# A change to a kernel

A Trainium2 kernel in raw Bass. Each change is traced through the code before it is run; then its result is given, and at the end why.

## The inputs

From the reference program:

~~~python
kernel_name = 'mk_xattn_seq_d4_seqx_r8_687a22'
~~~

The reference program's inputs, by name, type and shape:

~~~text
x: float32 [4, 256, 256]
ctx_2048: float32 [4, 64, 256]
mask_BxS2_ik0: int32 [4, 64]
mask_BxS2_bf1: bool [4, 64]
L0_xattn_q_w: float32 [256, 256]
L0_xattn_q_b: float32 [256]
L0_xattn_kv_w: float32 [256, 512]
L0_xattn_kv_b: float32 [512]
L0_xattn_out_w: float32 [256, 256]
L0_xattn_out_b: float32 [256]
L0_xattn_postnorm_w: float32 [256]
L0_xattn_mlp_w1: float32 [256, 1024]
L0_xattn_mlp_b1: float32 [1024]
L0_xattn_mlp_w2: float32 [1024, 256]
L0_xattn_mlp_b2: float32 [256]
L1_xattn_ln1_scale: float32 [256]
L1_xattn_ln1_offset: float32 [256]
L1_xattn_wq1: float32 [256, 2048]
L1_xattn_bq1: float32 [2048]
L1_xattn_wk1: float32 [256, 2048]
L1_xattn_bk1: float32 [2048]
L1_xattn_wv1: float32 [256, 2048]
L1_xattn_bv1: float32 [2048]
L1_xattn_wo1: float32 [2048, 256]
L1_xattn_bo1: float32 [256]
L1_xattn_bias_k1: float32 [1, 1, 16, 128]
L1_xattn_bias_v1: float32 [1, 1, 16, 128]
L1_xattn_ln2_scale: float32 [256]
L1_xattn_ln2_offset: float32 [256]
L1_xattn_wq2: float32 [256, 2048]
L1_xattn_bq2: float32 [2048]
L1_xattn_wk2: float32 [256, 2048]
L1_xattn_bk2: float32 [2048]
L1_xattn_wv2: float32 [256, 2048]
L1_xattn_bv2: float32 [2048]
L1_xattn_wo2: float32 [2048, 256]
L1_xattn_bo2: float32 [256]
L1_xattn_bias_k2: float32 [1, 1, 16, 128]
L1_xattn_bias_v2: float32 [1, 1, 16, 128]
L1_xattn_ln_mlp_scale: float32 [256]
L1_xattn_ln_mlp_offset: float32 [256]
L1_xattn_w_fc1: float32 [256, 1024]
L1_xattn_b_fc1: float32 [1024]
L1_xattn_w_fc2: float32 [1024, 256]
L1_xattn_b_fc2: float32 [256]
L2_xattn_ln1_w: float32 [256]
L2_xattn_ln1_b: float32 [256]
L2_xattn_q_w: float32 [256, 256]
L2_xattn_q_b: float32 [256]
L2_xattn_k_w: float32 [256, 256]
L2_xattn_k_b: float32 [256]
L2_xattn_v_w: float32 [256, 256]
L2_xattn_v_b: float32 [256]
L2_xattn_cproj_w: float32 [256, 256]
L2_xattn_cproj_b: float32 [256]
L2_xattn_ln2_w: float32 [256]
L2_xattn_ln2_b: float32 [256]
L2_xattn_fc_w: float32 [256, 1024]
L2_xattn_fc_b: float32 [1024]
L2_xattn_proj_w: float32 [1024, 256]
L2_xattn_proj_b: float32 [256]
L3_xattn_ln1_scale: float32 [256]
L3_xattn_ln1_offset: float32 [256]
L3_xattn_wq1: float32 [256, 2048]
L3_xattn_bq1: float32 [2048]
L3_xattn_wk1: float32 [256, 2048]
L3_xattn_bk1: float32 [2048]
L3_xattn_wv1: float32 [256, 2048]
L3_xattn_bv1: float32 [2048]
L3_xattn_wo1: float32 [2048, 256]
L3_xattn_bo1: float32 [256]
L3_xattn_bias_k1: float32 [1, 1, 16, 128]
L3_xattn_bias_v1: float32 [1, 1, 16, 128]
L3_xattn_ln2_scale: float32 [256]
L3_xattn_ln2_offset: float32 [256]
L3_xattn_wq2: float32 [256, 2048]
L3_xattn_bq2: float32 [2048]
L3_xattn_wk2: float32 [256, 2048]
L3_xattn_bk2: float32 [2048]
L3_xattn_wv2: float32 [256, 2048]
L3_xattn_bv2: float32 [2048]
L3_xattn_wo2: float32 [2048, 256]
L3_xattn_bo2: float32 [256]
L3_xattn_bias_k2: float32 [1, 1, 16, 128]
L3_xattn_bias_v2: float32 [1, 1, 16, 128]
L3_xattn_ln_mlp_scale: float32 [256]
L3_xattn_ln_mlp_offset: float32 [256]
L3_xattn_w_fc1: float32 [256, 1024]
L3_xattn_b_fc1: float32 [1024]
L3_xattn_w_fc2: float32 [1024, 256]
L3_xattn_b_fc2: float32 [256]
~~~

## The kernel

This version passes the check below. Parts that the changes do not touch are left out, as marked.

~~~python
import numpy as np
from contextlib import ExitStack
import concourse.bass as bass
from concourse import mybir
F32 = mybir.dt.float32
F32R = mybir.dt.float32r
I32 = mybir.dt.int32
U8 = mybir.dt.uint8
ACT = mybir.ActivationFunctionType
ALU = mybir.AluOpType
AX = mybir.AxisListType
P = 128
D = 256
DH = D // P
B = 4
S = 256
C = 64
TOK = B * S
TILES = TOK // P
H = 16
PAIRS = H // 2
HD = 16
HK = 128
F = 1024
FT = F // P
KEYS0 = S + C
VO = HD + 1
MASKED = -1.0e30
WIDTH = 4 * D + 1
RING = 4
WO = 3 * D + 1
VT0 = 5
ATTN = [("L1", 1), ("L1", 2), ("L3", 1), ("L3", 2)]
COLS = {}
def _col(name, n):
    COLS[name] = (sum(w for _, w in COLS.values()), n)
# ... lines 37 to 57 left out
NCOLS = sum(w for _, w in COLS.values())
ROWS = ["L0_out_b", "L0_mlp_b2", "L1_b_fc2", "L2_cproj_b", "L2_proj_b", "L3_b_fc2"]
UPDATES = [("L0", TILES), ("M0", B), ("T0", TILES), ("T1", TILES), ("M1", B),
           ("L2", TILES), ("M2", B), ("T2", TILES), ("T3", TILES), ("M3", B)]
def rows_before(phase):
    n = 0
    for name, k in UPDATES:
        if name == phase:
            return n
        n += k
    return n
def norms_before(phase):
    n = 0
    for name, k in UPDATES[1:]:
        if name == phase:
            return n
        n += k
    return n
def build(nc, t):
    ctx = ExitStack()
    with ctx:
        def sb(name, shape, dt=F32):
            return ctx.enter_context(nc.sbuf_tensor(name, shape, dt))
        def sem(name):
            return ctx.enter_context(nc.semaphore(name))
# ... lines 83 to 86 left out
        ident = sb("ident", [P, P])
        ones = sb("ones", [P, P])
        e16q = sb("e16q", [1, P])
        qb0 = sb("qb0", [P, DH])
# ... lines 91 to 95 left out
        def overlay(name, shape, dt):
            with nc.sbuf_tensor(name, shape, dt) as tile:
                return tile
        arena_r = overlay("arena_r", [P, 16384], F32R)
        arena = sb("arena", [P, 16384])
        A = arena[:, 0:8192].rearrange("p (d g r s k) -> p d g r s k", d=DH, g=2, r=PAIRS, s=4)
        VW = arena[:, 8192:16384].rearrange("p (b r n) -> p b r n", b=B, r=PAIRS)
# ... lines 103 to 107 left out
        ow0 = arena[:, 11264:11776].rearrange("p (d n) -> p d n", d=DH)
        prob0 = arena[:, 11776:11776 + 4 * 2 * KEYS0].rearrange("p (k n) -> p k n", k=4)
        x0 = arena[:, 14336:16384].rearrange("p (t n) -> p t n", t=TILES)
        HL = sb("HL", [P, DH, 2, KEYS0 + S], F32R)
        first_r = overlay("first_r", [P, 2 * 4 * KEYS0], F32R)
        K0 = first_r[:, :].rearrange("p (m j n) -> p m j n", m=2, j=4)
        PN = H * C + H
        prob = sb("prob", [P, 2, PN])
        wq = sb("wq", [P, 2, 2, D], F32R)
        VT = sb("VT", [P, 2, B * C])
        u = sb("u", [P, 2, D])
        vpart = sb("vpart", [P, 2, D])
        KC = arena[:, 9728:13824].rearrange("p (m b n) -> p m b n", m=4, b=B)
        VC = arena[:, 13824:14912].rearrange("p (b r e c) -> p b r e c", b=B, r=PAIRS, e=2)
# ... lines 122 to 127 left out
        bo = sb("bo", [1, 4, D])
        first_q = overlay("first_q", [P, 2 * 4 * 2 * S], F32R)
        Q0 = first_q[:, :].rearrange("p (m j e n) -> p m j e n", m=2, j=4, e=2)
        ring = sb("ring", [P, RING, WIDTH])
        wp2 = ring[:, 0:2, 0:4 * D]
# ... lines 133 to 140 left out
        KT = split_a[:, 0:4 * B * C].rearrange("p (k c n) -> p k c n", k=2, c=2)
# ... lines 142 to 149 left out
        neg_half = sb("neg_half", [P, 2])
        sq = sb("sq", [P, D + 1])
        pT_all = sb("pT_all", [P, 4 * VT0 * P])
        pT = pT_all[:, 0:2 * 8 * P].rearrange("p (k c n) -> p k c n", k=2, c=8)
        pT0 = pT_all[:, :].rearrange("p (k c n) -> p k c n", k=4, c=VT0)
        mx = sb("mx", [P, 2, H])
        mx2 = sb("mx2", [P, 2, H])
        sm = sb("sm", [P, 2, H])
        rinv = sb("rinv", [P, 2, H])
        nb = sb("nb", [P, 2, 2])
        qT2 = arena[:, 4096:5120].rearrange("p (k m n) -> p k m n", k=2, m=4)
        on = arena[:, 5120:5632].rearrange("p (k n) -> p k n", k=2)
        oT = sb("oT", [P, 2, DH, P])
        hid = arena[:, 0:4096].rearrange("p (k f n) -> p k f n", k=2, f=FT)
        hidL = arena_r[:, 0:4096].rearrange("p (k f n) -> p k f n", k=2, f=FT)
        hidH = arena_r[:, 5632:9728].rearrange("p (k f n) -> p k f n", k=2, f=FT)
        ps = ctx.enter_context(nc.psum_tensor("ps", [P, 8, 512], F32))
        spare_k = nc.dram_tensor("spare_k", (B, 2, 2, P, KEYS0), F32).ap()
        spare_q = nc.dram_tensor("spare_q", (B, 2, 2, P, S), F32).ap()
        in_vec = sem("in_vec")
        in_vw0 = sem("in_vw0")
        in_kin = sem("in_kin")
        in_w0 = sem("in_w0")
        in_base = sem("in_base")
        in_w1 = sem("in_w1")
        in_w2 = sem("in_w2")
        in_ln = sem("in_ln")
        in_l2 = sem("in_l2")
        in_ring = [sem(f"in_ring{i}") for i in range(RING)]
        stored = sem("stored")
        pool_set = sem("pool_set")
        consts_ready = sem("consts_ready")
        mask_ready = sem("mask_ready")
        kvd_ready = sem("kvd_ready")
        xb_ready = sem("xb_ready")
        proj_ps = sem("proj_ps")
        proj_act = sem("proj_act")
        proj_dve = sem("proj_dve")
        s0_ps = sem("s0_ps")
        nb_ready = sem("nb_ready")
        p0_ready = sem("p0_ready")
        hl_out = [sem(f"hl_out{i}") for i in range(2)]
        in_k0 = [sem(f"in_k0_{i}") for i in range(2)]
        in_q0 = [sem(f"in_q0_{i}") for i in range(2)]
        q0_set = sem("q0_set")
        w0_scaled = sem("w0_scaled")
        base_ps = sem("base_ps")
        base_copied = sem("base_copied")
        hl_ready = sem("hl_ready")
        v0_ps = sem("v0_ps")
        v0_ready = sem("v0_ready")
        pv0_ps = sem("pv0_ps")
        o0_ready = sem("o0_ready")
        rinv0_ready = sem("rinv0_ready")
        w0_pool = sem("w0_pool")
        t0_ps = sem("t0_ps")
        pt0_ready = sem("pt0_ready")
        kv_ps = sem("kv_ps")
        k_ready = sem("k_ready")
        k_rest = sem("k_rest")
        v_ready = sem("v_ready")
        g_ready = sem("g_ready")
        u_ready = sem("u_ready")
        wq_ready = sem("wq_ready")
        vpart_ready = sem("vpart_ready")
        vacc_ready = sem("vacc_ready")
        crow_ps = sem("crow_ps")
        crow_ready = sem("crow_ready")
        a_ps = sem("a_ps")
        a_act = sem("a_act")
        vw_ps = sem("vw_ps")
        vw_act = sem("vw_act")
        vw_dve = sem("vw_dve")
        z_ready = sem("z_ready")
        zT_ps = sem("zT_ps")
        h_ready = sem("h_ready")
        s_ps = sem("s_ps")
        s_used = sem("s_used")
        s_half = sem("s_half")
        sub_half = sem("sub_half")
        e_half = sem("e_half")
        p_half = sem("p_half")
        e_ready = sem("e_ready")
        rinv_ready = sem("rinv_ready")
        p_ready = sem("p_ready")
        pT_ps = sem("pT_ps")
        pT_act = sem("pT_act")
        o_ps = sem("o_ps")
        rows_done = sem("rows_done")
        kc_step = sem("kc_step")
        kc_clear = sem("kc_clear")
# ... lines 241 to 260 left out
        def col(name, i=0, n=1):
            at = COLS[name][0] + i
            return cols[:, at:at + n]
        PASSES = ((0, 0), (0, 1), (1, 0))
        HALF = H // 2 * C
        def up_slot(l, b, f):
            if l == 2 and b == 0:
                bank, half = ((2, 4, 5, 6)[f // 2], f % 2)
            else:
                bank, half = f // 2, f % 2
            return ps[:, bank, half * 256:(half + 1) * 256]
        TURN_M = ((7, 7), (5, 5), (4, 2), (5, 5))
        def turn_bank(l, b):
            return TURN_M[l][b] if b < 2 else 4
        JOBS = [("kc", m) for m in range(4)] + [("vc", b) for b in range(B)]
        NJ = len(JOBS)
        def step0(n):
            quad, s = n // 4, n % 4
            return quad // 4, 2 * (quad % 4) + s % 2, s // 2
        def base0_out(t):
            bank = 7 - t if t < 4 else 7
            return ps[:, bank, 0:S] if t % 2 else ps[:, bank, 0:KEYS0]
        def v0_out(b, j):
            if j < 2:
                return ps[:, 7 if b else 3, 256 * j:256 * j + 256]
            return ps[:, 7 if b else 2, 0:P]
        block = ctx.enter_context(nc.Block())
        SEQ = (0, 1, 3, 4)
        @block.sync
        def _(sp):
            sp.dma_start(w0, t["w0"]).then_inc(in_base, 16)
            sp.dma_start(kinT[:, :, 0, :], t["kinT"][:, :, 0, :]).then_inc(in_base, 16)
            sp.dma_start(cols[:, :], t["cols"]).then_inc(in_vec, 16)
            sp.dma_start(mask_i[:, :], t["mask_i"]).then_inc(in_vec, 16)
            sp.dma_start(mask_u[:, :], t["mask_u"]).then_inc(in_vec, 16)
            sp.dma_start(bo[:, :, :], t["bo"]).then_inc(in_vec, 16)
            sp.dma_start(arena[:, 10752:11264].rearrange("p (d n) -> p d n", d=DH), t["vw0"]).then_inc(in_vw0, 16)
            def load_mlp(l):
                if l > 0:
                    sp.wait_ge(rows_done, rows_before(f"M{l - 1}") + B)
                sp.dma_start(w1[:, :, :], t["w1"][l]).then_inc(in_w1, 16)
                sp.dma_start(w2[:, :, :], t["w2"][l]).then_inc(in_w2, 16)
            def load_keys(a):
                if a >= 2:
                    sp.wait_ge(wq_ready, (a - 1) * H)
                sp.dma_start(lnb[:, a % 2, :, 0:D], t["lnb"][a]).then_inc(in_ln, 16)
                for h in range(H):
                    n = a * H + h
                    if n >= RING:
                        sp.wait_ge(vw_ps, n - RING + 1)
                        sp.wait_ge(vpart_ready, n - RING + 1)
                    sp.dma_start(ring[:, n % RING, :], t["heads"][a, h]).then_inc(in_ring[n % RING], 16)
            def spread0(b, m):
                q = 2 * b + m
                for w, (spare, at) in enumerate(((spare_k, slice(0, KEYS0)), (spare_q, slice(KEYS0, KEYS0 + S)))):
                    sp.wait_ge(hl_ready, 2 * q + w + 1)
                    sp.dma_start(spare[b, m].rearrange("c p n -> p c n"), HL[:, m, :, at].bitcast(F32))\
                        .then_inc(hl_out[w], 16)
                if b >= 1:
                    sp.wait_ge(s0_ps, 16 * (b - 1) + 8 * m + 8)
                if q == 0:
                    sp.wait_ge(mask_ready, 1)
                    sp.wait_ge(consts_ready, 1)
                sp.dma_start(K0[96:97, m, :, 0:C].bitcast(F32),
                             mask0[96:97, b * C:(b + 1) * C].bitcast(F32).unsqueeze(1).broadcast_to([1, 4, C]))\
                    .then_inc(in_k0[m], 16)
                sp.wait_ge(hl_out[0], 16 * (q + 1))
                for block, part in enumerate((0, 1, 0)):
                    sp.dma_start(K0[32 * block:32 * block + 32, m, :, :].bitcast(F32),
                                 spare_k[b, m, part].rearrange("(j q) n -> q j n", j=4)).then_inc(in_k0[m], 16)
                sp.wait_ge(hl_out[1], 16 * (q + 1))
                if q == 0:
                    sp.wait_ge(q0_set, 1)
                for block, part in enumerate((0, 0, 1)):
                    for e in range(2):
                        at = 32 * block + 16 * e
                        sp.dma_start(Q0[at:at + 16, m, :, e, :].bitcast(F32),
                                     spare_q[b, m, part].rearrange("(j e q) n -> e q j n", j=4, e=2)[e])\
                            .then_inc(in_q0[m], 16)
            spread0(0, 0)
            sp.dma_start(kinT[:, :, 1:B, :], t["kinT"][:, :, 1:B, :]).then_inc(in_kin, 16)
            spread0(0, 1)
            sp.dma_start(ctxT[:, :, :, :], t["ctxT"]).then_inc(in_w0, 16)
            sp.dma_start(ow0, t["ow0"]).then_inc(in_w0, 16)
            sp.dma_start(x[:, :, :], t["x"]).then_inc(in_w0, 16)
            sp.dma_start(brow[:, :, :], t["brow"]).then_inc(in_w0, 16)
            load_mlp(0)
            for b in range(1, B):
                spread0(b, 0)
                spread0(b, 1)
            sp.wait_ge(s0_ps, TILES * PAIRS)
            load_keys(0)
            load_mlp(1)
            load_keys(1)
            sp.wait_ge(vw_ps, 2 * H)
            sp.wait_ge(vpart_ready, 2 * H)
            sp.dma_start(wp2, t["wp2"]).then_inc(in_l2, 16)
            sp.dma_start(vw2, t["vw2"]).then_inc(in_l2, 16)
            sp.wait_ge(rows_done, rows_before("M1"))
            sp.dma_start(ctxD, t["ctxD"]).then_inc(in_l2, 16)
            load_mlp(2)
            sp.wait_ge(rows_done, rows_before("M2"))
            load_keys(2)
            load_mlp(3)
            load_keys(3)
            for b in range(B):
                sp.wait_ge(rows_done, rows_before("M3") + b + 1)
                sp.dma_start(t["out"][b], x[:, 2 * b:2 * b + 2, :]).then_inc(stored, 16)
            sp.wait_ge(stored, 16 * B)
        @block.gpsimd
        def _(pool):
            g = nc.gpsimd
            g.memset(ones[:, :], 1.0).then_inc(pool_set, 1)
            g.memset(V0, 0.0).then_inc(pool_set, 1)
            g.memset(ident[:, :], 0.0).then_inc(pool_set, 1)
            g.memset(e16q[:, :], 0.0).then_inc(pool_set, 1)
            pool.wait_ge(pool_set, 4)
            g.memset(K0[96:97, :, :, :].bitcast(F32), 0.0).then_inc(pool_set, 1)
            g.memset(Q0[96:97, :, :, :, :].bitcast(F32), 1.0).then_inc(pool_set, 1)
            pool.wait_ge(pool_set, 6)
            g.affine_select(out=ident[:, :], in_=ident[:, :], compare_op=ALU.not_equal, fill=1.0,
                            base=0, pattern=[[-1, P]], channel_multiplier=1).then_inc(pool_set, 1)
            g.memset(e16q[:, :].rearrange("p (q r) -> p q r", q=4)[:, :, HD:HD + 1], 1.0).then_inc(pool_set, 1)
            g.memset(lnb[:, :, 1, D:D + 1], 1.0).then_inc(pool_set, 1)
            pool.wait_ge(pool_set, 9)
            g.memset(neg_half[:, :], -0.5).then_inc(consts_ready, 1)
            pool.wait_ge(consts_ready, 1)
            def add_row(dst, n, name):
                g.tensor_tensor(dst[:, n, :], x[:, n, :], brow[:, ROWS.index(name), :], ALU.add).then_inc(xb_ready, 1)
            pool.wait_ge(in_vec, 64)
            def keys(a, heads):
                scale, shift = lnb[:, a % 2, 0, 0:D], lnb[:, a % 2, 1, 0:D]
                for h in heads:
                    n = a * H + h
                    k = n % 2
                    if h == 0:
                        pool.wait_ge(in_ln, 16 * (a + 1))
                        g.tensor_tensor(shift, shift, scale, ALU.subtract).then_inc(g_ready, 1)
                    pool.wait_ge(in_ring[n % RING], 16 * (n // RING + 1))
                    if n >= 2:
                        pool.wait_ge(wq_ready, n - 1)
                    g.tensor_tensor(u[:, k, :], ring[:, n % RING, 512:768], scale, ALU.mult).then_inc(u_ready, 1)
                    pool.wait_ge(vpart_ready, n + 1)
                    if h == 0:
                        if a > 0:
                            pool.wait_ge(crow_ps, a)
                        g.tensor_copy(vacc[:, :], vpart[:, k, :]).then_inc(vacc_ready, 1)
                    else:
                        pool.wait_ge(vacc_ready, n)
                        g.tensor_tensor(vacc[:, :], vacc[:, :], vpart[:, k, :], ALU.add).then_inc(vacc_ready, 1)
            def split_weights(l, j):
                c, high = j // 2, j % 2 == 0
                part = slice(c % 2 * 512, c % 2 * 512 + 512)
                two = slice(2 * (c - 4), 2 * (c - 4) + 2)
                w = w1[:, c // 2, part] if c < 4 else w2[:, two, :]
                wH = w1H[:, c // 2, part] if c < 4 else w2H[:, two, :]
                wL = w1L[:, c // 2, part] if c < 4 else w2L[:, two, :]
                if j == 0:
                    pool.wait_ge(in_w1, 16 * (l + 1))
                if j == 8:
                    pool.wait_ge(in_w2, 16 * (l + 1))
                if high:
                    g.tensor_copy(wH, w).then_inc(w_step, 1)
                else:
                    pool.wait_ge(w_step, 8 * l + c + 1)
                    g.tensor_tensor(wL, w, wH.bitcast(F32), ALU.subtract).then_inc(w_split, 1)
            def power(phase, i, width):
                n, k = norms_before(phase) + i, i % 2
                pool.wait_ge(var_ready, n + 1)
                g.tensor_tensor(rstd[:, k, 0:width], var[:, k, 0:width], neg_half[:, 0:width], ALU.pow)\
                    .then_inc(rstd_ready, 1)
            for n in range(TILES * PAIRS):
                pool.wait_ge(rinv0_ready, n + 1)
                w = prob0[:, n % 4, :].rearrange("p (e c) -> p e c", e=2)
                g.tensor_tensor(w, w, rinv[:, n % 2, 0:2].unsqueeze(2).broadcast_to([P, 2, KEYS0]), ALU.mult)\
                    .then_inc(w0_pool, 1)
                if n == 4:
                    pool.wait_ge(in_w0, 16 * 4)
                if 4 <= n < TILES + 4:
                    add_row(x0, n - 4, "L0_out_b")
# ... lines 441 to 444 left out
            def first_norms(a):
                power(f"T{a}", 0, 1)
                power(f"T{a}", 1, 1)
            def tokens(a):
                for n in range(TILES):
# ... lines 450 to 452 left out
                    if n == 0:
                        pool.wait_ge(crow_ready, a + 1)
                    pool.wait_ge(z_ready, SEQ[a] * TILES + n + 1)
                    g.tensor_tensor(x[:, n, :], x[:, n, :], crow[:, :], ALU.add).then_inc(xb_ready, 1)
                    pool.wait_ge(rinv_ready, 8 * a + n + 1)
                    pm = prob[:, k, 0:HALF].rearrange("p (h c) -> p h c", c=C)
                    g.tensor_tensor(pm, pm, rinv[:, k, 0:H // 2].unsqueeze(2).broadcast_to([P, H // 2, C]), ALU.mult)\
                        .then_inc(p_ready, 1)
                    if a % 2 == 1:
# ... lines 462 to 465 left out
            def mlp_rows(l, name):
                for b in range(B):
                    if b + 2 < B:
                        power(f"M{l}", b + 2, 2)
                    for n in (2 * b, 2 * b + 1):
                        if l > 0:
                            pool.wait_ge(zm_ready, l * B + b + 1)
                        add_row(x, n, name)
                    for pair in range(FT // 2):
                        two = slice(2 * pair, 2 * pair + 2)
                        pool.wait_ge(hid_ready, (l * B + b) * FT + 2 * pair + 2)
                        g.tensor_tensor(hidL[:, (b + 1) % 2, two, :], hid[:, (b + 1) % 2, two, :], hidH[:, b % 2, two, :].bitcast(F32),
                                        ALU.subtract).then_inc(hidL_ready, 1)
                    if l == 1 and b == 1:
                        pool.wait_ge(rows_done, rows_before("M1"))
                        g.memset(arena[:, 9728:14912], 0.0).then_inc(kc_step, 1)
                        pool.wait_ge(kc_step, 1)
                        g.memset(VC[0:C, :, :, 0, HD:VO], 1.0).then_inc(kc_clear, 1)
                        pool.wait_ge(kc_clear, 1)
                        g.memset(VC[C:P, :, :, 1, HD:VO], 1.0).then_inc(kc_clear, 1)
                        pool.wait_ge(kc_clear, 2)
            pool.wait_ge(xb_ready, TILES)
            mlp_rows(0, "L0_mlp_b2")
            keys(0, range(2))
# ... lines 490 to 499 left out
            for n in range(TILES):
                if n + 2 < TILES:
                    power("L2", n + 2, 1)
                pool.wait_ge(z_ready, 2 * TILES + n + 1)
                add_row(x, n, "L2_cproj_b")
                if n >= 4:
# ... lines 506 to 520 left out
        def _(pe):
# ... lines 522 to 536 left out
            def turn_m(l, b):
                n, k = l * B + b, b % 2
                pe.wait_ge(zm_ready, n + 1)
                if b >= 1:
                    pe.wait_ge(hm_ready, n)
                for d in range(DH):
                    for u in range(2):
                        at = d * 256 + u * P
                        last = nc.tensor.transpose(ps[:, turn_bank(l, b), at:at + P],
                                                   z[:, k, u, d * P:(d + 1) * P], ident[:, :])
                last.then_inc(zmT_ps, 1)
# ... lines 548 to 562 left out
                    last.then_inc(f1_ps, 1)
                    if f == FT // 2 - 1 and 1 <= b < B - 1:
                        turn_m(l, b + 1)
            def down(l, b):
                n, k = l * B + b, b % 2
                if b == 0:
                    pe.wait_ge(w_split, 8 * l + 8)
                else:
                    pe.wait_ge(rows_done, rows_before(f"M{l}") + b)
                for u in range(2):
                    at = slice(u * P, (u + 1) * P)
                    for f in range(FT):
                        if u == 0 and f % 2 == 0:
                            pe.wait_ge(hidL_ready, (n * FT + f) // 2 + 1)
                        o = ps[:, 5 + u, 0:D]
                        mm(o, hidH[:, k, f, at], w2H[:, f, :], start=(f == 0), stop=False)
                        mm(o, hidH[:, k, f, at], w2L[:, f, :], start=False, stop=False)
                        last = mm(o, hidL[:, 1 - k, f, at], w2H[:, f, :], start=False, stop=(f == FT - 1))
                last.then_inc(f2_ps, 1)
            def attend0():
                N = TILES * PAIRS
                def base(t):
                    b, m, w = t // 4, t // 2 % 2, t % 2
                    if t == 1:
                        pe.wait_ge(w0_scaled, 1)
                    for d in range(DH):
                        last = mm(base0_out(t), w0[:, w, d, m * P:(m + 1) * P], kinT[:, d, b, C * w:KEYS0],
                                  start=(d == 0), stop=(d == 1))
                    last.then_inc(base_ps, 1)
                def values_of(b, j):
                    o = v0_out(b, j)
                    if j < 2:
                        for v in range(2):
                            for d in range(DH):
                                at = C * j + v * P
                                last = mm(o[:, v * P:(v + 1) * P], kinT[:, d, b, at:at + P], vw0[:, d, :, j, :],
                                          start=(d == 0), stop=(d == 1))
                    else:
                        for d in range(DH):
                            mm(o[0:C, 0:P], kinT[:, d, b, S:KEYS0], vw0[:, d, :, 0, :], start=(d == 0), stop=(d == 1))
                            last = mm(o[C:P, 0:P], kinT[:, d, b, 0:C], vw0[:, d, :, 1, :], start=(d == 0), stop=(d == 1))
                    last.then_inc(v0_ps, 1)
                def scores(n):
                    b, r, u = step0(n)
                    m, j = r // 4, r % 4
                    if n % 8 == 0:
                        pe.wait_ge(in_k0[m], 64 * (b + 1))
                        pe.wait_ge(in_q0[m], 96 * (b + 1))
                    if n == 1:
                        pe.wait_ge(v0_ready, 3)
                    if n >= 2:
                        pe.wait_ge(p0_ready, n - 1)
                    for e in range(2):
                        last = mm(ps[:, 2 * (n % 2) + e, 0:KEYS0], Q0[0:97, m, j, e, u * P:(u + 1) * P],
                                  K0[0:97, m, j, :], start=True, stop=True)
                    last.then_inc(s0_ps, 1)
                def turn(n):
                    pe.wait_ge(w0_pool, n + 1)
                    if n == 0:
                        pe.wait_ge(hl_ready, 4)
                    else:
                        pe.wait_ge(pt0_ready, n)
                    for c in range(VT0):
                        last = nc.tensor.transpose(ps[:, 4 + c // 4, (c % 4) * P:(c % 4 + 1) * P],
                                                   prob0[:, n % 4, c * P:(c + 1) * P], ident[:, :])
                    last.then_inc(t0_ps, 1)
                def values(n):
                    pe.wait_ge(pt0_ready, n + 2)
                    if n % 16 == 0:
                        pe.wait_ge(v0_ready, 3 * (n // 16) + 3)
                    if n % 8 == 0 and n > 0:
                        pe.wait_ge(o0_ready, n // 8)
                    for c in range(VT0):
                        for i in (n, n + 1):
                            b, r, u = step0(i)
                            at = slice(32 * (r % 4), 32 * (r % 4) + 32)
                            last = mm(ps[at, 6, u * P:(u + 1) * P], V0[:, b, c, r, :], pT0[:, i % 4, c, :],
                                      start=(c == 0), stop=(c == VT0 - 1))
                    last.then_inc(pv0_ps, 1)
                def output(g):
                    if g == 0:
                        pe.wait_ge(in_w0, 16 * 4)
                    pe.wait_ge(o0_ready, 2 * (g // 2 + 1))
                    bank = 6 if g == TILES - 2 else 7
                    for d in range(DH):
                        last = mm(ps[:, bank, 256:512], oT0[:, g // 2 % 2, g % 2, d, :], ow0[:, d, :],
                                  start=(d == 0), stop=(d == 1))
                    last.then_inc(o_ps, 1)
                def aside(step, b):
                    more = b + 1 < B
                    t = 4 * (b + 1)
# ... lines 654 to 686 left out
                for j in range(3):
                    values_of(0, j)
                pe.wait_ge(consts_ready, 1)
                for i in range(N + 4):
                    if i < N:
# ... lines 692 to 723 left out
            def turn_z(tile, n, bank=7):
                k = tile % 2
                pe.wait_ge(z_ready, n + 1)
                if n >= 1:
                    pe.wait_ge(h_ready, n)
                for d in range(DH):
                    last = nc.tensor.transpose(ps[:, bank, d * P:(d + 1) * P], z[:, k, 0, d * P:(d + 1) * P], ident[:, :])
                last.then_inc(zT_ps, 1)
# ... lines 732 to 761 left out
            def tokens(a, seq):
                base = seq * TILES
                pe.wait_ge(a_act, H * (a + 1))
                def constant_row():
                    pe.wait_ge(vacc_ready, H * (a + 1))
                    pe.wait_ge(vw_act, H * (a + 1))
                    pe.wait_ge(vw_dve, H * (a + 1))
                    mm(ps[:, 6, 0:D], ones[:, :], vacc[:, :], start=True, stop=False)
                    mm(ps[:, 6, 0:D], ones[0:1, :], bo[:, a, :], start=False, stop=True).then_inc(crow_ps, 1)
                def scores(g):
                    n, k, b = base + g, g % 2, g // 2
                    pe.wait_ge(h_ready, n + 1)
                    if g >= 1:
                        pe.wait_ge(s_used, n)
                    sl = slice(2 * (b % 2), 2 * (b % 2) + 2)
                    for half in range(2):
                        cols_of = slice(4 * half, 4 * half + 4)
                        for d in range(DH):
                            last = mm(ps[:, half, :], hT[:, k, d, 0:P],
                                      A[:, d, b // 2, cols_of, sl, :].rearrange("p r s k -> p r (s k)"),
                                      start=(d == 0), stop=(d == 1))
                        last.then_inc(s_half if half == 0 else s_ps, 1)
                def turn_p(g):
                    n, k = base + g, g % 2
                    pe.wait_ge(p_ready, 8 * a + g + 1)
                    pe.wait_ge(p_half, 8 * a + g + 1)
                    if n >= 1:
                        pe.wait_ge(pT_act, n)
                    for c in range(PAIRS):
                        last = nc.tensor.transpose(ps[:, 3 + c // 4, (c % 4) * P:(c % 4 + 1) * P],
                                                   prob[:, k, c * P:(c + 1) * P], ident[:, :])
                    last.then_inc(pT_ps, 1)
                def output(g):
                    n, k, b = base + g, g % 2, g // 2
                    pe.wait_ge(pT_act, n + 1)
                    if g == 0:
                        pe.wait_ge(crow_ready, a + 1)
                    else:
                        pe.wait_ge(rows_done, rows_before(f"T{a}") + g)
                    for c in range(PAIRS):
                        last = mm(ps[:, 6, 0:D], pT[:, k, c, :], VW[:, b, c, :], start=(c == 0), stop=(c == PAIRS - 1))
                    last.then_inc(o_ps, 1)
# ... lines 804 to 837 left out
                def queries(g):
                    pe.wait_ge(h_ready, base + g + 1)
                    if g >= 1:
                        pe.wait_ge(q_ready, g)
                    for m in range(4):
                        for d in range(DH):
                            last = mm(ps[:, 4, m * P:(m + 1) * P], wp2[:, d, m * P:(m + 1) * P], hT[:, g % 2, d, 0:P],
                                      start=(d == 0), stop=(d == 1))
                    last.then_inc(q_ps, 1)
                def scores(g):
                    k, b = g % 2, g // 2
                    pe.wait_ge(q_ready, g + 1)
                    for m in range(4):
                        last = mm(ps[:, m, 0:4 * C], qT2[:, k, m, :], KC[:, m, b, :], start=True, stop=True)
                    last.then_inc(s_ps, 1)
                def turn_p(g):
                    n, k = base + g, g % 2
                    pe.wait_ge(e_ready, n + 1)
                    pe.wait_ge(pT_act, n)
                    for c in range(PAIRS):
                        last = nc.tensor.transpose(ps[:, 5 + c // 4, (c % 4) * P:(c % 4 + 1) * P],
                                                   prob[:, k, c * P:(c + 1) * P], ident[:, :])
                    last.then_inc(pT_ps, 1)
                def values(g):
                    n, k, b = base + g, g % 2, g // 2
                    pe.wait_ge(pT_act, n + 1)
                    for r in range(PAIRS):
                        at = 256 + r % 4 * 2 * VO
                        last = mm(ps[:, r // 4, at:at + 2 * VO], pT[:, k, r, :],
                                  VC[:, b, r, :, :].rearrange("p e c -> p (e c)"), start=True, stop=True)
                    last.then_inc(pv_ps, 1)
                def output(g):
                    pe.wait_ge(oT_ready, g + 1)
                    for d in range(DH):
                        last = mm(ps[:, 3, 256:512], oT[:, g % 2, d, :], vw2[:, 1, d, :], start=(d == 0), stop=(d == 1))
                    last.then_inc(o_ps, 1)
# ... lines 874 to 965 left out
        def _(act):
            a_ = nc.scalar.activation
            def copy(out, in_, bias):
                if bias is None:
                    return a_(out, in_, ACT.Copy)
                return a_(out, in_, ACT.Identity, bias=bias)
            act.wait_ge(pool_set, 1)
            a_(mx2[:, 0, 0:1], ones[:, 0:1], ACT.Exp)
            act.wait_ge(in_vec, 64)
            def base0(t):
                m, w = t // 2 % 2, t % 2
                b, at = t // 4, slice(KEYS0, KEYS0 + S) if w else slice(0, KEYS0)
                act.wait_ge(base_ps, t + 1)
                if b >= 1:
                    act.wait_ge(hl_out[w], 16 * (2 * (b - 1) + m + 1))
                if t == 1:
                    act.wait_ge(w0_scaled, 2)
                a_(HL[:, m, 0, at], base0_out(t), ACT.Identity,
                   bias=qb0[:, m:m + 1] if w else col("L0_k_b", m)).then_inc(base_copied, 1)
            def values_of0(b, j):
                act.wait_ge(v0_ps, 3 * b + max(j, 1) + 1)
                o = v0_out(b, j)
                if j < 2:
                    last = a_(V0[:, b, 3 * j:3 * j + 2, :, HD * j:HD * j + HD],
                              o.rearrange("p (t r c) -> p t r c", t=2, r=PAIRS), ACT.Copy)
                else:
                    a_(V0[0:C, b, 2, :, 0:HD], o[0:C, 0:P].rearrange("p (r c) -> p r c", r=PAIRS), ACT.Copy)
                    last = a_(V0[C:P, b, 2, :, HD:2 * HD], o[C:P, 0:P].rearrange("p (r c) -> p r c", r=PAIRS), ACT.Copy)
                last.then_inc(v0_ready, 1)
            def exp0(n):
                act.wait_ge(nb_ready, n + 1)
                if n >= 2:
                    act.wait_ge(rinv0_ready, n - 1)
                if n >= 4:
                    act.wait_ge(t0_ps, n - 3)
                for e in range(2):
                    last = a_(prob0[:, n % 4, e * KEYS0:(e + 1) * KEYS0], ps[:, 2 * (n % 2) + e, 0:KEYS0], ACT.Exp,
                              bias=nb[:, n % 2, e:e + 1], scale=-1.0, accum_out=sm[:, n % 2, e:e + 1])
                last.then_inc(p0_ready, 1)
            def values0(half):
                b, d = half // 2, half % 2
                act.wait_ge(pv0_ps, 4 * (half + 1))
                if b >= 2 and d == 0:
                    act.wait_ge(o_ps, 2 * (b - 1))
                a_(oT0[:, b % 2, :, d, :], ps[:, 6, 0:2 * P].rearrange("p (u n) -> p u n", u=2), ACT.Identity,
                   bias=col("L0_v_b", d)).then_inc(o0_ready, 1)
            def turned_o(n, bias, at):
                k = n % 2
                act.wait_ge(oT_ps, n + 1)
                for d in range(DH):
                    last = a_(oT[:, k, d, :], ps[:, 7, at + d * P:at + (d + 1) * P], ACT.Identity, bias=col(bias, d))
                last.then_inc(oT_ready, 1)
            MLP = (("L0_postnorm_w", "zero", "L0_mlp_b1", ACT.Gelu_apprx_tanh),
# ... lines 1019 to 1021 left out
            def turned_m(l, b):
                n, k = l * B + b, b % 2
                scale, offset, _, _ = MLP[l]
                act.wait_ge(zmT_ps, n + 1)
                for dst in (hT, hH):
                    for d in range(DH):
                        last = a_(dst[:, k, d, :], ps[:, turn_bank(l, b), d * 256:(d + 1) * 256], ACT.Identity,
                                  scale=col(scale, d), bias=col(offset, d))
                last.then_inc(hm_ready, 1)
            def gelus(l, b, fs):
                n = l * B + b
                _, _, bias, gelu = MLP[l]
                for f in fs:
                    if f % 2 == 0:
                        act.wait_ge(f1_ps, n * FT + f + 2)
                    a_(hidH[:, b % 2, f, :], up_slot(l, b, f), gelu, bias=col(bias, f))
                    a_(hid[:, (b + 1) % 2, f, :], up_slot(l, b, f), gelu, bias=col(bias, f)).then_inc(hid_ready, 1)
                    if f == FT // 2 - 1 and 1 <= b < B - 1:
                        turned_m(l, b + 1)
            N = TILES * PAIRS
            for t in range(4):
                base0(t)
            act.wait_ge(consts_ready, 1)
            for j in range(3):
                values_of0(0, j)
# ... lines 1047 to 1067 left out
            def plus_one(n, bank=7):
                act.wait_ge(zT_ps, n + 1)
                a_(hT[:, n % 2, :, 0:P], ps[:, bank, 0:D].rearrange("p (d n) -> p d n", d=DH), ACT.Identity,
                   bias=ones[:, 0:1]).then_inc(h_ready, 1)
            def scaled(n, scale, offset, bank=7):
                k = n % 2
                act.wait_ge(zT_ps, n + 1)
                for d in range(DH):
                    last = a_(hT[:, k, d, 0:P], ps[:, bank, d * P:(d + 1) * P], ACT.Identity,
                              scale=col(scale, d), bias=col(offset, d))
                last.then_inc(h_ready, 1)
            def mlp(l):
                for b in range(1, B):
                    if b >= 2:
                        act.wait_ge(f2_ps, l * B + b - 1)
                    gelus(l, b, range(FT))
# ... lines 1084 to 1117 left out
                def turned_p(g):
                    n, k = base + g, g % 2
                    act.wait_ge(pT_ps, n + 1)
                    for half in range(2):
                        last = a_(pT[:, k, 4 * half:4 * half + 4, :],
                                  ps[:, 3 + half, :].rearrange("p (c n) -> p c n", c=4), ACT.Copy)
                    last.then_inc(pT_act, 1)
# ... lines 1125 to 1191 left out
        def _(dve):
            v = nc.vector
            steps = [0]
            def link(ins):
                steps[0] += 1
                ins.then_inc(dve_step, 1)
                dve.wait_ge(dve_step, steps[0])
            def copy(out, in_, bias):
                if bias is None:
                    return v.tensor_copy(out, in_)
                return v.tensor_scalar(out, in_, bias, None, ALU.add)
            v.memset(Q0[0:96, :, :, :, :].bitcast(F32), 0.0).then_inc(q0_set, 1)
            dve.wait_ge(in_base, 32)
            v.tensor_scalar(w0[:, 1, :, :], w0[:, 1, :, :], -1.0 / HD, None, ALU.mult).then_inc(w0_scaled, 1)
# ... lines 1206 to 1214 left out
            def split0(t):
                m, w = t // 2 % 2, t % 2
                at = slice(KEYS0, KEYS0 + S) if w else slice(0, KEYS0)
                dve.wait_ge(base_copied, t + 1)
                v.scalar_tensor_tensor(HL[:, m, 1, at], base0_out(t),
                                       qb0[:, m:m + 1] if w else col("L0_k_b", m), HL[:, m, 0, at].bitcast(F32),
                                       ALU.add, ALU.subtract).then_inc(hl_ready, 1)
            for t in range(4):
                split0(t)
            def max0(n):
                dve.wait_ge(s0_ps, n + 1)
                if n >= 2:
                    dve.wait_ge(p0_ready, n - 1)
                j = 2 * (n % 2)
                v.tensor_reduce(nb[:, n % 2, :], ps[:, j:j + 2, 0:KEYS0], AX.X, ALU.min).then_inc(nb_ready, 1)
            def copy0(n):
                dve.wait_ge(t0_ps, n + 1)
                if n >= 4:
                    dve.wait_ge(pv0_ps, (n - 4) // 2 + 1)
                v.tensor_copy(pT0[:, n % 4, :, :].rearrange("p c n -> p (c n)"),
                              ps[:, 4:6, :].rearrange("p q n -> p (q n)")[:, 0:VT0 * P]).then_inc(pt0_ready, 1)
            def invert0(n):
                k = n % 2
                dve.wait_ge(p0_ready, n + 1)
                if n >= 2:
                    dve.wait_ge(w0_pool, n - 1)
                v.reciprocal(rinv[:, k, 0:2], sm[:, k, 0:2]).then_inc(rinv0_ready, 1)
            def rows0(g):
                dve.wait_ge(o_ps, g + 1)
                dve.wait_ge(xb_ready, g + 1)
                bank = 6 if g == TILES - 2 else 7
                v.tensor_tensor(x0[:, g, :], ps[:, bank, 256:512], x0[:, g, :], ALU.add).then_inc(rows_done, 1)
            def spread(src, k, u, rms):
                if rms:
                    link(v.tensor_tensor_reduce(sq[:, 0:D], src, src, 1.0 / D, 0.0, ALU.mult, ALU.add, mv[:, k, u, 1:2]))
                else:
                    link(v.bn_stats(stat[:, k, u, :], src))
                    link(v.bn_aggr(mv[:, k, u, :], stat[:, k, u, :]))
                return v.tensor_scalar(var[:, k, u:u + 1], mv[:, k, u, 1:2], 1e-6 if rms else 1e-5, None, ALU.add)
            def normalise(dst, src, k, u, rms):
                if rms:
                    return v.tensor_scalar(dst, src, rstd[:, k, u:u + 1], None, ALU.mult)
                return v.tensor_scalar(dst, src, mv[:, k, u, 0:1], rstd[:, k, u:u + 1], ALU.subtract, ALU.mult)
            def mlp_spread(l, b):
                src, rms = (x0, True) if l == 0 else (x, False)
                for u in range(2):
                    last = spread(src[:, 2 * b + u, :], b % 2, u, rms)
                last.then_inc(var_ready, 1)
            def mlp_z(l, b):
                src, rms = (x0, True) if l == 0 else (x, False)
                k = b % 2
                if b >= 2:
                    dve.wait_ge(zmT_ps, l * B + b - 1)
                elif l >= 1:
                    dve.wait_ge(zT_ps, (1, 2, 4)[l - 1] * TILES + TILES - 1 + b)
                dve.wait_ge(rstd_ready, norms_before(f"M{l}") + b + 1)
                for u in range(2):
                    last = normalise(z[:, k, u, :], src[:, 2 * b + u, :], k, u, rms)
                last.then_inc(zm_ready, 1)
            def mlp_split(l, b):
                dve.wait_ge(hm_ready, l * B + b + 1)
                v.tensor_tensor(hL[:, b % 2, :, :], hT[:, b % 2, :, :], hH[:, b % 2, :, :].bitcast(F32), ALU.subtract)\
                    .then_inc(hs_ready, 1)
            N = TILES * PAIRS
# ... lines 1279 to 1315 left out
            def keys_rest(a, h):
                n = a * H + h
                dve.wait_ge(v_ready, n + 1)
                v.scalar_tensor_tensor(KT[:, n % 2, 1, :], ps[:, n % 2, 0:B * C], kvd[:, 0, n:n + 1],
                                       KT[:, n % 2, 0, :].bitcast(F32), ALU.add, ALU.subtract).then_inc(k_rest, 1)
            def mlp(l):
                base = l * B
                def add(b):
                    dve.wait_ge(f2_ps, base + b + 1)
                    dve.wait_ge(xb_ready, TILES * XB_AT[f"M{l}"] + 2 * b + 2)
                    v.tensor_tensor(x[:, 2 * b:2 * b + 2, :], ps[:, 5:7, 0:D], x[:, 2 * b:2 * b + 2, :], ALU.add)\
                        .then_inc(rows_done, 1)
# ... lines 1328 to 1346 left out
            def first_z2():
                tile_spread(0)
                tile_spread(1)
                for g in range(2):
                    tile_z("L2", 2 * TILES + g, g)
                    tile_spread(g + 2)
# ... lines 1353 to 1366 left out
            def tile_spread(g):
                spread(x[:, g, :], g % 2, 0, False).then_inc(var_ready, 1)
            def tile_z(phase, n, g):
                k = g % 2
                if n >= 2:
                    dve.wait_ge(zT_ps, n - 1)
                dve.wait_ge(rstd_ready, norms_before(phase) + g + 1)
                normalise(z[:, k, 0, :], x[:, g, :], k, 0, False).then_inc(z_ready, 1)
            def tokens(a, seq):
                base = seq * TILES
                def softmax(g):
# ... lines 1378 to 1382 left out
                    def of(stats, half):
                        return stats[:, k, part[half]].unsqueeze(2).broadcast_to([P, H // 2, C])
                    for half in range(2):
                        if half == 0:
# ... lines 1387 to 1406 left out
                def add(g):
                    dve.wait_ge(o_ps, TILES + base + g + 1)
                    dve.wait_ge(xb_ready, TILES * XB_AT[f"T{a}"] + g + 1)
                    v.tensor_tensor(x[:, g, :], ps[:, 6, 0:D], x[:, g, :], ALU.add).then_inc(rows_done, 1)
# ... lines 1411 to 1435 left out
            def attend2(seq):
# ... lines 1437 to 1442 left out
                def queries(g):
                    dve.wait_ge(q_ps, g + 1)
                    v.tensor_tensor(qT2[:, g % 2, :, :], ps[:, 4, :].rearrange("p (m n) -> p m n", m=4),
                                    col("L2_q_b", 0, 4).unsqueeze(2).broadcast_to([P, 4, P]), ALU.add)\
                        .then_inc(q_ready, 1)
                def values(g):
                    k = g % 2
                    dve.wait_ge(pv_ps, g + 1)
                    o = ps[:, 0:2, 256:256 + PAIRS * VO].rearrange("p q (h c) -> p q h c", h=PAIRS)
                    rk = rinv[:, k, :].rearrange("p (q h) -> p q h", q=2)
                    link(v.reciprocal(rk, o[:, :, :, HD]))
                    v.tensor_tensor(on[:, k, :].rearrange("p (q h c) -> p q h c", q=2, h=PAIRS), o[:, :, :, 0:HD],
                                    rk.unsqueeze(3).broadcast_to([P, 2, PAIRS, HD]), ALU.mult).then_inc(on_ready, 1)
                tile_z("L2", base + 2, 2)
                queries(0)
                for i in range(TILES + 3):
# ... lines 1459 to 1462 left out
                    if i < TILES:
# ... lines 1464 to 1467 left out
                        link(v.tensor_reduce(mj, main, AX.X, ALU.max))
                        v.tensor_tensor(pm, main, mj.unsqueeze(3).broadcast_to([P, 4, 4, C]), ALU.subtract)\
                            .then_inc(s_used, 1)
                    if i == TILES:
# ... lines 1472 to 1492 left out
            XB_AT = {"M0": 1, "T0": 2, "T1": 3, "M1": 4, "L2": 5, "M2": 6, "T2": 7, "T3": 8, "M3": 9}
# ... lines 1494 to 1508 left out
def _halves(w):
    return np.ascontiguousarray(np.asarray(w).reshape(-1, P, w.shape[-1]).transpose(1, 0, 2))
def _padded(w):
    out = np.zeros((w.shape[0], H, 32), w.dtype)
    out[:, :, :HD] = w.reshape(w.shape[0], H, HD)
    return out.reshape(w.shape[0], H * 32)
def _padded_bias(v, row16):
    out = np.zeros((H, 32), v.dtype)
    out[:, :HD] = v.reshape(H, HD)
    out[:, HD] = row16
    return out.reshape(4, P).T
def _layout(i):
# ... lines 1521 to 1524 left out
    kin = np.concatenate([i["ctx_2048"], i["x"]], axis=1)
    kinT = _halves(np.ascontiguousarray(kin.reshape(B * KEYS0, D).T)).reshape(P, DH, B, KEYS0)
    cT = np.ascontiguousarray(i["ctx_2048"].reshape(B * C, D).T)
    cTs = np.ascontiguousarray(cT.reshape(D, 2, 2, C)[:, :, ::-1].reshape(D, B * C))
# ... lines 1529 to 1573 left out
def kernel(**inputs):
# ... lines 1575 to 1578 left out
    for name, a in _layout(inputs).items():
        a = np.ascontiguousarray(a)
        arrays[f"in_{name}_dram"] = a
        t[name] = nc.dram_tensor(f"in_{name}_dram", a.shape, mybir.dt.from_np(a.dtype), kind="ExternalInput").ap()
    t["mask_i"] = t["mask_i"].broadcast_to([P, B * C])
    t["brow"] = t["brow"].unsqueeze(0).broadcast_to([P, len(ROWS), D])
    t["lnb"] = [t["lnb"][a].unsqueeze(0).broadcast_to([P, 2, D]) for a in range(4)]
    out = nc.dram_tensor("out_0_dram", (B, S, D), F32, kind="ExternalOutput").ap()
    t["out"] = [out[b].rearrange("(u p) n -> p u n", p=P) for b in range(B)]
# ... lines 1588 to 1591 left out
~~~

## The check

Each version is built for the chip and then run in the instruction-level simulator with its race detector on. The run must end, and the outputs must be finite and agree with the reference within bounds. A version can fail by a data race, a semaphore race, a deadlock, NaN or inf, wrong values, a read of memory that it has not written, or a refusal by the build. The simulator fills memory that was never written with NaN and refuses most reads of bytes that still belong to an earlier tile.

## Change 1, to the kernel above

~~~diff
--- before.py
+++ after.py
@@ -192,6 +192,7 @@
         in_k0 = [sem(f"in_k0_{i}") for i in range(2)]
         in_q0 = [sem(f"in_q0_{i}") for i in range(2)]
         q0_set = sem("q0_set")
+        row_set = sem("row_set")
         w0_scaled = sem("w0_scaled")
         base_ps = sem("base_ps")
         base_copied = sem("base_copied")
@@ -320,7 +321,7 @@
                     sp.wait_ge(s0_ps, 16 * (b - 1) + 8 * m + 8)
                 if q == 0:
                     sp.wait_ge(mask_ready, 1)
-                    sp.wait_ge(consts_ready, 1)
+                    sp.wait_ge(row_set, 16)
                 sp.dma_start(K0[96:97, m, :, 0:C].bitcast(F32),
                              mask0[96:97, b * C:(b + 1) * C].bitcast(F32).unsqueeze(1).broadcast_to([1, 4, C]))\
                     .then_inc(in_k0[m], 16)
@@ -329,14 +330,18 @@
                     sp.dma_start(K0[32 * block:32 * block + 32, m, :, :].bitcast(F32),
                                  spare_k[b, m, part].rearrange("(j q) n -> q j n", j=4)).then_inc(in_k0[m], 16)
                 sp.wait_ge(hl_out[1], 16 * (q + 1))
-                if q == 0:
-                    sp.wait_ge(q0_set, 1)
                 for block, part in enumerate((0, 0, 1)):
                     for e in range(2):
                         at = 32 * block + 16 * e
                         sp.dma_start(Q0[at:at + 16, m, :, e, :].bitcast(F32),
                                      spare_q[b, m, part].rearrange("(j e q) n -> e q j n", j=4, e=2)[e])\
                             .then_inc(in_q0[m], 16)
+            sp.wait_ge(q0_set, 1)
+            sp.dma_start(K0[96:97, :, :, :].bitcast(F32).rearrange("p m j n -> p (m j n)"),
+                         first_q[0:1, 0:2 * 4 * KEYS0].bitcast(F32)).then_inc(row_set, 16)
+            sp.wait_ge(pool_set, 1)
+            sp.dma_start(first_q[96:97, :].bitcast(F32).rearrange("p (k n) -> p k n", n=P),
+                         ones[96:97, :].unsqueeze(1).broadcast_to([1, 32, P])).then_inc(row_set, 16)
             spread0(0, 0)
             sp.dma_start(kinT[:, :, 1:B, :], t["kinT"][:, :, 1:B, :]).then_inc(in_kin, 16)
             spread0(0, 1)
@@ -375,14 +380,11 @@
             g.memset(ident[:, :], 0.0).then_inc(pool_set, 1)
             g.memset(e16q[:, :], 0.0).then_inc(pool_set, 1)
             pool.wait_ge(pool_set, 4)
-            g.memset(K0[96:97, :, :, :].bitcast(F32), 0.0).then_inc(pool_set, 1)
-            g.memset(Q0[96:97, :, :, :, :].bitcast(F32), 1.0).then_inc(pool_set, 1)
-            pool.wait_ge(pool_set, 6)
             g.affine_select(out=ident[:, :], in_=ident[:, :], compare_op=ALU.not_equal, fill=1.0,
                             base=0, pattern=[[-1, P]], channel_multiplier=1).then_inc(pool_set, 1)
             g.memset(e16q[:, :].rearrange("p (q r) -> p q r", q=4)[:, :, HD:HD + 1], 1.0).then_inc(pool_set, 1)
             g.memset(lnb[:, :, 1, D:D + 1], 1.0).then_inc(pool_set, 1)
-            pool.wait_ge(pool_set, 9)
+            pool.wait_ge(pool_set, 7)
             g.memset(neg_half[:, :], -0.5).then_inc(consts_ready, 1)
             pool.wait_ge(consts_ready, 1)
             def add_row(dst, n, name):
@@ -605,6 +607,8 @@
                 def scores(n):
                     b, r, u = step0(n)
                     m, j = r // 4, r % 4
+                    if n == 0:
+                        pe.wait_ge(row_set, 32)
                     if n % 8 == 0:
                         pe.wait_ge(in_k0[m], 64 * (b + 1))
                         pe.wait_ge(in_q0[m], 96 * (b + 1))
~~~

### Trace

1. The diff, hunk by hunk.
   - Adds `row_set = sem("row_set")`.
   - In `spread0`, at `q == 0`, replaces `sp.wait_ge(consts_ready, 1)` by `sp.wait_ge(row_set, 16)`, just before the mask DMA into `K0[96:97, m, :, 0:C]`.
   - Removes `if q == 0: sp.wait_ge(q0_set, 1)` before the Q0 DMAs. Before `spread0(0, 0)` it adds a wait on `q0_set`, a DMA into `K0[96:97]` from `first_q[0:1, ...]`, a wait on `pool_set` 1, and a DMA into `first_q[96:97]` from `ones[96:97]`. Both DMAs increment `row_set` by 16.
   - In the gpsimd block, removes the two memsets of row 96 and the wait on 6; the wait on 9 becomes 7.
   - In `scores`, adds `pe.wait_ge(row_set, 32)` at `n == 0`.

2. Pool counts. Four memsets precede `pool.wait_ge(pool_set, 4)`. Then come the `affine_select`, the `e16q` memset and the `lnb` memset, which makes 4 + 3 = 7. The new constant matches. The only other printed wait is the ScalarE one, `act.wait_ge(pool_set, 1)`, which is still met.

3. Shapes of the first DMA. `K0` row 96 holds m = 2, j = 4, n = KEYS0 = 320, so 2560 elements; the source `first_q[0:1, 0:2 * 4 * KEYS0]` is also 2560. The merged dims are contiguous. Both sides are one partition of SBUF at 4 bytes per element. The shapes agree.

4. Shapes of the second DMA. `first_q` has 2 * 4 * 2 * 256 = 4096 columns. The destination becomes [1, 32, 128]; the source `ones[96:97, :].unsqueeze(1).broadcast_to([1, 32, P])` is [1, 32, 128]. Only the source repeats, and the destination names each element once. This is legal.

5. Who writes the sources? `v.memset(Q0[0:96, ...], 0.0).then_inc(q0_set, 1)` covers partition 0, all 4096 columns, and is the first VectorE instruction. `sp.wait_ge(q0_set, 1)` precedes the read. `g.memset(ones[:, :], 1.0)` is the first Pool instruction and raises `pool_set` to 1; `sp.wait_ge(pool_set, 1)` precedes the second read. Both sources are written in time, and neither wait depends on anything later in sync's list, so no cycle arises here.

6. Does moving the `q0_set` wait lose anything for the Q0 DMAs? They overwrite partitions 0 to 95 after the memset. Sync now waits on `q0_set` earlier in its own program, so the memset is still ordered before those DMAs.

7. Does dropping `consts_ready` at sync lose anything else? That wait used to cover the Pool memsets of row 96. Those bytes now come from the two DMAs, so `row_set` must carry the order. `mask0` is still under `mask_ready`.

8. Run sync by hand. It waits on `q0_set`, issues DMA X (`K0[96:97]`, 16 on `row_set`), waits on `pool_set`, and issues DMA Y (`first_q[96:97]`, 16 on `row_set`). Nothing waits on `row_set` between X and Y: `pool_set` belongs to a Pool memset and says nothing of X. Both may be in flight together. `spread0(0, 0)` then waits on `hl_ready` 1 and 2 and issues the two spare copies, and after `mask_ready` it reaches `sp.wait_ge(row_set, 16)`.

9. Which increments can meet 16? The total is 32. The wait is for half, and X and Y feed the same semaphore. Is X's completion implied? The Trainium skill's page "DMA: Bandwidth & Descriptors" says that a DMA's 16 arrives in pieces from engines that finish independently, that two in-flight DMAs on one semaphore can pass a wait meant for the first alone, and that completion is not FIFO per issuing engine. Here X has outer size 2560 or 1 depending on how it is carried, and Y has 32, so the engine counts may also differ. On HWDGE the sequencer writes 16 − k at once. So Y's 16, or a mixture, can raise `row_set` to 16 with X unfinished.

10. Does a later or earlier wait close it? `hl_ready` comes from VectorE's `split0`, which waits on `base_copied`. That chain has its roots in `in_base`, `base_ps` and related semaphores, none of which follows `row_set`. `mask_ready` is produced in left-out lines, but no printed line other than sync's and `scores`' waits on `row_set`. Nothing printed orders X before the wait passes.

11. What does the weak wait guard? The mask DMA writes `K0[96:97, 0, :, 0:C]`, bytes that X also zeroes. If X lands later, mask values become zeros. Also, X reads `first_q[0:1]`, which the Q0 DMA for block 0, e = 0 later overwrites. `hl_out` orders that write after the spare copies, which sync issues after X. The mask DMA and X would be unordered accesses following from the same weak wait.

12. Contrast with other counted DMA waits. `dve.wait_ge(in_base, 32)` waits for the full sum of two loads, `pool.wait_ge(in_vec, 64)` for four, and `in_w0` for `16 * 4` over four loads. The waits `16 * (q + 1)` on `hl_out[w]` concern DMAs that sync itself waits for before issuing the next on that semaphore. So those counts name complete sets; the 16 on `row_set` does not.

13. `pe.wait_ge(row_set, 32)` in `scores(0)` is the full total, so the matmul over `Q0[0:97, ...]` and `K0[0:97, ...]` sees both rows landed. PE issues scores in program order, so later trips inherit it. That wait is sound and cannot deadlock, since sync issues both DMAs before anything that depends on PE scores. It does not repair sync's earlier wait.

14. Weighing. Shapes, sources, counts and liveness hold. The fault is the partial wait in step 9: `row_set` at 16 can be met by increments of either of two unordered DMAs. It is present on every schedule, because no wait lies between their completions. The overlapping writes to `K0[96:97]` are its consequence; with benign timing the values could still come out right, but the detector runs on orderings. The expected report is a semaphore race on `row_set`, with a data race on `K0` row 96 as the nearest alternative.

Verdict before the run: it fails with a semaphore race (chance of passing: 7 in 100).

### Result

The version failed with a semaphore race.

~~~text
SemaphoreRace: SP (I-69) waits for semaphore $132 row_set >= 16, which can be met by SP (I-60) (incremented it to 16) and also by SP (I-62) (incremented it to 32): on hardware the wait may pass after either.
~~~

## Trying a fix

Step 9 found it: at `sp.wait_ge(row_set, 16)` (I-69), I-60 raises the count to 16 and I-62 to 32, but either can satisfy 16. The repair counts both DMAs before row 96 is overwritten; waiting for 32 does so without serialising them. No other printed wait repeats the slip.

~~~diff
--- before.py
+++ after.py
@@ -322,5 +322,5 @@
                 if q == 0:
                     sp.wait_ge(mask_ready, 1)
-                    sp.wait_ge(row_set, 16)
+                    sp.wait_ge(row_set, 32)
                 sp.dma_start(K0[96:97, m, :, 0:C].bitcast(F32),
                              mask0[96:97, b * C:(b + 1) * C].bitcast(F32).unsqueeze(1).broadcast_to([1, 4, C]))\
~~~

The wait now names the complete sum of the two increments, so the mask DMA follows the zeroing of row 96, and the Q0 DMAs follow the read of `first_q[0:1]`. Both DMAs are issued before it and need nothing later, so no cycle arises. The matching PE wait stays at 32. The remaining risk is a second fault in left-out lines that leaned on `consts_ready` at sync; printed uses show none. Chance of passing: 93 in 100.

The patched version passed the check.

The pass confirms that the full count of 32 at sync removes the reported race and that no other fault shows under the check; the patched version was not run on a chip. The patch cures the fault and keeps the two row DMAs free to overlap. It gives up only the freedom of the mask DMA, and of what sync issues after it, to start before the ones row has landed. A semaphore for each row would keep that freedom too.

## Why change 1 failed

The rule comes from the message, and the Trainium skill's DMA page agrees: DMAs in flight on one semaphore can fill each other's count, so a wait for part of the sum names none of them.

A chip can be harmed too (not run): if the zero row lands after the mask DMA, `K0[96:97, 0, :, 0:C]` loses its mask. In the kernel before the change, `pool.wait_ge(pool_set, 6)` and `pool.wait_ge(pool_set, 9)` ahead of the `consts_ready` increment covered both row memsets.

The trace in hindsight. Step 9 decided it. One step is false: step 2 says "The only other printed wait is the ScalarE one", yet the diff adds `sp.wait_ge(pool_set, 1)`, which step 5 itself quotes; nothing changes, as the memset of `ones` is Pool's first increment. The access named in step 11 that was unordered with the zero-row DMA, the mask DMA, goes with the same wait: the patched version waits for 32 before it. Step 10 left open the producers of `mask_ready` in left-out lines; the message settles that they gave no order.

To carry over. When several DMAs that nothing orders increment one semaphore, check that every wait on it, not only the last consumer's, counts each of them that is not ordered after that wait; a count that leaves one of these out names no particular DMA.
